# Splitting the edge-feature load on the sync queue into two loads and pacing them against the scatter-adds

A Trainium2 kernel in raw Bass, reviewed for correctness before it was run.

## The reference

~~~python
import numpy as np
import jax
import jax.numpy as jnp
def _softmax(x, axis=-1):
    return jax.nn.softmax(x, axis=axis)
def _gelu(x):
    return jax.nn.gelu(x, approximate=True)
def _silu(x):
    return jax.nn.silu(x)
def _sigmoid(x):
    return jax.nn.sigmoid(x)
def _layernorm(x, axis=-1, eps=1e-05):
    m = jnp.mean(x, axis=axis, keepdims=True)
    v = jnp.var(x, axis=axis, keepdims=True)
    return (x - m) / jnp.sqrt(v + eps)
def _scatter_add(tgt, idx, src, axis=0):
    return tgt.at[idx].add(src)
def _segment_sum(src, seg, n):
    return jax.ops.segment_sum(src, seg, n)
kernel_name = 'mk_gnn_resnorm_d1_gnn_r32_399ebe'
def setup_inputs(seed: int=0):
    np.random.seed(seed)
    _w = jnp.asarray
    def _rec_inputs():
        import jax
        import jax.numpy as jnp
        _gk = jax.random.key(seed)
        x = -1.686e-05 + 1 * jax.random.normal(jax.random.fold_in(_gk, 1), (50000, 160), jnp.float32)
        src = jax.random.randint(jax.random.fold_in(_gk, 2), (50000,), 0, 50000, jnp.int32)
        dst = jnp.minimum((50000 * jax.random.uniform(jax.random.fold_in(_gk, 3), (50000,)) ** 2.0).astype(jnp.int32), 49999)
        _o = jnp.argsort(dst, stable=True)
        src = src[_o]
        dst = dst[_o]
        edge_attr_32 = 0.000196303 + 1.00016 * jax.random.normal(jax.random.fold_in(_gk, 11), (50000, 32), jnp.float32)
        node_vec1 = -0.00915711 + 0.999674 * jax.random.normal(jax.random.fold_in(_gk, 13), (50000, 1), jnp.float32)
        return (x, src, dst, edge_attr_32, node_vec1)
    x, src, dst, edge_attr_32, node_vec1 = _rec_inputs()
    def _L0_gnn_setup():
        import jax, jax.numpy as jnp
        import numpy as np
        MUL0_N, MUL1_N = (64, 32)
        MUL0_E, MUL1_E = (8, 8)
        MUL0_H, MUL1_H = (64, 32)
        N_NODES, N_EDGES = (50000, 25000)
        D_NODE = MUL0_N + 3 * MUL1_N
        D_EDGE = MUL0_E + 3 * MUL1_E
        D_HID = MUL0_H + 3 * MUL1_H
        def _split(x, mul0, mul1):
            s = x[..., :mul0]
            v = x[..., mul0:].reshape(x.shape[0], mul1, 3)
            return (s, v)
        def fctp_messages(x, e, W1, W2, W3, W4):
            xs, xv = _split(x, MUL0_N, MUL1_N)
            es, ev = _split(e, MUL0_E, MUL1_E)
            inv_sqrt2 = 1.0 / np.sqrt(2.0)
            s1 = jnp.einsum('ea,eb,abc->ec', xs, es, W1) * (1.0 / np.sqrt(MUL0_N * MUL0_E))
            s2 = jnp.einsum('eai,ebi,abc->ec', xv, ev, W2) * (1.0 / (np.sqrt(3.0) * np.sqrt(MUL1_N * MUL1_E)))
            out_s = (s1 + s2) * inv_sqrt2
            v1 = jnp.einsum('ea,ebi,abc->eci', xs, ev, W3) * (1.0 / np.sqrt(MUL0_N * MUL1_E))
            v2 = jnp.einsum('eai,eb,abc->eci', xv, es, W4) * (1.0 / np.sqrt(MUL1_N * MUL0_E))
            out_v = (v1 + v2) * inv_sqrt2
            return jnp.concatenate([out_s, out_v.reshape(out_v.shape[0], -1)], axis=-1)
        key = jax.random.key(seed)
        ks = jax.random.split(key, 12)
        node_features = jax.random.normal(ks[0], (N_NODES, D_NODE), dtype=jnp.float32)
        edge_index = jax.random.randint(ks[1], (2, N_EDGES), 0, N_NODES, dtype=jnp.int64)
        edge_attr_tensor = jax.random.normal(ks[2], (N_EDGES, D_EDGE), dtype=jnp.float32)
        node_attr_scalar_raw = jax.random.normal(ks[3], (N_NODES, 1), dtype=jnp.float32)
        W1 = jax.random.normal(ks[4], (MUL0_N, MUL0_E, MUL0_H), dtype=jnp.float32)
        W2 = jax.random.normal(ks[5], (MUL1_N, MUL1_E, MUL0_H), dtype=jnp.float32)
        W3 = jax.random.normal(ks[6], (MUL0_N, MUL1_E, MUL1_H), dtype=jnp.float32)
        W4 = jax.random.normal(ks[7], (MUL1_N, MUL0_E, MUL1_H), dtype=jnp.float32)
        Wm = jax.random.normal(ks[8], (D_HID, D_HID), dtype=jnp.float32) / np.sqrt(D_HID)
        bm = jnp.zeros((D_HID,), dtype=jnp.float32)
        Wu = jax.random.normal(ks[9], (D_NODE + D_HID, D_NODE), dtype=jnp.float32) / np.sqrt(D_NODE + D_HID)
        bu = jnp.zeros((D_NODE,), dtype=jnp.float32)
        return {'node_features': node_features, 'edge_index': edge_index, 'edge_attr_tensor': edge_attr_tensor, 'node_attr_scalar_raw': node_attr_scalar_raw, 'W1': W1, 'W2': W2, 'W3': W3, 'W4': W4, 'Wm': Wm, 'bm': bm, 'Wu': Wu, 'bu': bu}
    _L0_gnn_all = _L0_gnn_setup()
    _L0_gnn_in = {k: v for k, v in _L0_gnn_all.items() if k in ('W1', 'W2', 'W3', 'W4', 'Wm', 'bm', 'Wu', 'bu')}
    del _L0_gnn_all
    return {'x': x, 'src': src, 'dst': dst, 'edge_attr_32': edge_attr_32, 'node_vec1': node_vec1, 'L0_gnn_W1': _L0_gnn_in['W1'], 'L0_gnn_W2': _L0_gnn_in['W2'], 'L0_gnn_W3': _L0_gnn_in['W3'], 'L0_gnn_W4': _L0_gnn_in['W4'], 'L0_gnn_Wm': _L0_gnn_in['Wm'], 'L0_gnn_bm': _L0_gnn_in['bm'], 'L0_gnn_Wu': _L0_gnn_in['Wu'], 'L0_gnn_bu': _L0_gnn_in['bu']}
def reference(x, src, dst, edge_attr_32, node_vec1, L0_gnn_W1, L0_gnn_W2, L0_gnn_W3, L0_gnn_W4, L0_gnn_Wm, L0_gnn_bm, L0_gnn_Wu, L0_gnn_bu):
    import jax
    import jax.numpy as jnp
    def _L0_gnn_ref(node_features, edge_index, edge_attr_tensor, node_attr_scalar_raw, W1, W2, W3, W4, Wm, bm, Wu, bu):
        import jax, jax.numpy as jnp
        import numpy as np
        MUL0_N, MUL1_N = (64, 32)
        MUL0_E, MUL1_E = (8, 8)
        MUL0_H, MUL1_H = (64, 32)
        N_NODES, N_EDGES = (50000, 25000)
        D_NODE = MUL0_N + 3 * MUL1_N
        D_EDGE = MUL0_E + 3 * MUL1_E
        D_HID = MUL0_H + 3 * MUL1_H
        def _split(x, mul0, mul1):
            s = x[..., :mul0]
            v = x[..., mul0:].reshape(x.shape[0], mul1, 3)
            return (s, v)
        def fctp_messages(x, e, W1, W2, W3, W4):
            xs, xv = _split(x, MUL0_N, MUL1_N)
            es, ev = _split(e, MUL0_E, MUL1_E)
            inv_sqrt2 = 1.0 / np.sqrt(2.0)
            s1 = jnp.einsum('ea,eb,abc->ec', xs, es, W1) * (1.0 / np.sqrt(MUL0_N * MUL0_E))
            s2 = jnp.einsum('eai,ebi,abc->ec', xv, ev, W2) * (1.0 / (np.sqrt(3.0) * np.sqrt(MUL1_N * MUL1_E)))
            out_s = (s1 + s2) * inv_sqrt2
            v1 = jnp.einsum('ea,ebi,abc->eci', xs, ev, W3) * (1.0 / np.sqrt(MUL0_N * MUL1_E))
            v2 = jnp.einsum('eai,eb,abc->eci', xv, es, W4) * (1.0 / np.sqrt(MUL1_N * MUL0_E))
            out_v = (v1 + v2) * inv_sqrt2
            return jnp.concatenate([out_s, out_v.reshape(out_v.shape[0], -1)], axis=-1)
        row, col = (edge_index[0], edge_index[1])
        tp = fctp_messages(node_features[col], edge_attr_tensor, W1, W2, W3, W4)
        messages = tp @ Wm + bm
        agg = jax.ops.segment_sum(messages, row, num_segments=N_NODES)
        upd = jnp.concatenate([node_features, agg], axis=-1) @ Wu + bu
        return node_features + upd
    edge_index = jnp.stack([src, dst])
    x = _layernorm(x + _L0_gnn_ref(x, edge_index, edge_attr_32, node_vec1, L0_gnn_W1, L0_gnn_W2, L0_gnn_W3, L0_gnn_W4, L0_gnn_Wm, L0_gnn_bm, L0_gnn_Wu, L0_gnn_bu), axis=-1)
    return x
_drawn_inputs = setup_inputs
def setup_inputs(seed=0):
    import zlib
    import numpy as np
    out = dict(_drawn_inputs(seed))
    spreads = {'L0_gnn_bm': (0.0, 0.1), 'L0_gnn_bu': (0.0, 0.1)}
    factors = {}
    for name, (base, spread) in spreads.items():
        noise = np.random.default_rng([zlib.crc32(name.encode()), seed]).standard_normal(out[name].shape)
        drawn = base * np.exp(spread * noise) if base else spread * noise
        out[name] = jnp.asarray(drawn.astype(out[name].dtype))
    for name, factor in factors.items():
        out[name] = (out[name] * factor).astype(out[name].dtype)
    return out
~~~

## The kernel before

This version passed the check below.

~~~python
import itertools
from contextlib import ExitStack
import concourse.bass as bass
from concourse import mybir
F32 = mybir.dt.float32
BF16 = mybir.dt.bfloat16
I32 = mybir.dt.int32
U32 = mybir.dt.uint32
ALU = mybir.AluOpType
ACT = mybir.ActivationFunctionType
P = 128
TILES = 4
M1 = 4
NODES_A = 8
GN = P * NODES_A
AHEAD = 16
AGG_BUFS = 3
Y_BUFS = 5
GE = P * TILES
D = 160
NS, NV, DE = 64, 32, 32
ET = 10
NPROD = 22
USES = 6
ROUNDS = 8
XW = 224
MW = D + 1
SET_ROWS = 8
EPS = 1e-5
PACKED = {"ident": P, "eye4": NV, "sum": NV, "trash": TILES, "dup": 2, "w1": 4 * NS, "w2": 2 * NS, "w3": P,
          "w4": 2 * NV, "wux_a": D, "wux_b": D}
def shift(group, by, m=M1):
    j, u = group
    return j + (u + by) // m, (u + by) % m
def number(group, m=M1):
    return group[0] * m + group[1]
def at_least(group, least, m=M1):
    return not isinstance(group[0], int) or number(group, m) >= least
def run_slots(engine, slot, first, last, loop_from, loop_to, m=M1):
    assert loop_from % m == 0 and loop_to % m == 0
    for s in range(first, loop_from):
        slot((s // m, s % m))
    with engine.Fori(loop_from // m, loop_to // m) as j:
        for u in range(m):
            slot((j, u))
    for s in range(loop_to, last):
        slot((s // m, s % m))
def build(nc, x, x_rows, x_t, dst_idx, src_idx, src_row, e_rep, packed, packed_first, bu, out):
    n_nodes = x.shape[0]
    n_groups = dst_idx.shape[0]
    n_rows = (n_nodes + 2 * P + 1 + P - 1) // P * P
    full = n_nodes // GN
    rest = (n_nodes - full * GN) // NODES_A
    n_out = full + (rest > 0)
    assert rest * NODES_A + full * GN == n_nodes and n_out > AHEAD
    agg = nc.dram_tensor("agg", [n_rows, D], F32, kind="Internal").ap()
    with ExitStack() as ctx:
        def sb(name, shape, dt=F32):
            return ctx.enter_context(nc.sbuf_tensor(name, shape, dt))
        def two(name, shape, dt=F32):
            return [sb(f"{name}{u}", shape, dt) for u in range(2)]
        def four(name, shape, dt=F32):
            return [sb(f"{name}{u}", shape, dt) for u in range(M1)]
        def sem(name):
            return ctx.enter_context(nc.semaphore(name))
        packed_sb = sb("packed_sb", [P, sum(PACKED.values())])
        at = dict(zip(PACKED, itertools.accumulate([0, *PACKED.values()])))
        part = lambda name: packed_sb[:, at[name]:at[name] + PACKED[name]]
        ident_sb, eye4_sb, sum_sb = part("ident"), part("eye4"), part("sum")
        trash_sb, dup_sb = part("trash"), part("dup")
        w1_sb = part("w1").rearrange("p (t c) -> p t c", t=4)
        w2_sb = part("w2").rearrange("p (t c) -> p t c", t=2)
        w3_sb = part("w3")
        w4_sb = part("w4").rearrange("p (t c) -> p t c", t=2)
        wux_a, wux_b = part("wux_a"), part("wux_b")
        taken_bf = sb("taken_bf", [P, 1], BF16)
        wc_s = sb("wc_s", [P, D])
        wc_v = sb("wc_v", [97, D])
        start_rows = sb("start_rows", [P, SET_ROWS * D])
        dst_sb = four("dst_sb", [P, TILES], I32)
        src_sb = four("src_sb", [P, TILES], I32)
        row_sb = four("row_sb", [P, GE], I32)
        e_sb = two("e_sb", [P, ET, GE])
        xg = two("xg", [P, TILES, XW])
        spread = sb("spread", [P, TILES, 3 * P])
        A_sb = two("A_sb", [P, GE])
        prod = two("prod", [P, NPROD, GE])
        S_sb = two("S_sb", [P, GE])
        V_sb = two("V_sb", [97, GE])
        neg_src = two("neg_src", [P, TILES])
        apart = sb("apart", [P, TILES, 2 * P])
        same = two("same", [P, TILES, 2 * P])
        met = two("met", [P, 2, P], BF16)
        msg = two("msg", [P, TILES, MW])
        summed = four("summed", [P, 2, 2 * MW])
        moved = sb("moved", [P, TILES])
        row_idx = four("row_idx", [P, TILES], I32)
        stage = prod[0][:, :, :].rearrange("p n e -> p (n e)")
        wm_a, wm_b = stage[:, 0:225], stage[0:32, 225:450]
        wu2_a, wu2_b = stage[:, 450:610], stage[0:32, 610:770]
        nodes = prod[0][:, :, :].rearrange("p n e -> p (n e)")
        NB = GN * D // P
        an = [nodes[:, b * NB:(b + 1) * NB] for b in range(AGG_BUFS)]
        yn = [nodes[:, (AGG_BUFS + b) * NB:(AGG_BUFS + b + 1) * NB] for b in range(Y_BUFS)]
        homes = [prod[1][:, :, :], e_sb[0][:, :, :], e_sb[1][:, :, :]]
        xT = [home.rearrange("p n e -> p (n e)")[:, b * NB:(b + 1) * NB]
              for home, count in zip(homes, (8, 4, 4)) for b in range(count)]
        assert len(xT) == AHEAD
        stats = two("stats", [P, NODES_A, 6])
        mv = two("mv", [P, NODES_A, 2])
        eps_sb = sb("eps_sb", [P, 1])
        std = two("std", [P, NODES_A])
        rstd = two("rstd", [P, NODES_A])
        shift_n = two("shift_n", [P, NODES_A])
        ps = ctx.enter_context(nc.psum_tensor("ps", [P, 8, 512], F32))
        M_BANK, S_BANK, V_BANK, T_BANK = 0, 2, 3, 4
        msg_ps = ps[:, M_BANK:M_BANK + 2, 0:2 * MW]
        def t_bank(g, k):
            return T_BANK + (g[1] * USES + k) % 4
        consts_in = sem("consts_in")
        start_rows_in = sem("start_rows_in")
        start_rows_set = sem("start_rows_set")
        table_set = [sem(f"table_set{u}") for u in range(6)]
        dst_in = [sem(f"dst_in{u}") for u in range(M1)]
        src_in = [sem(f"src_in{u}") for u in range(M1)]
        es_in = [sem(f"es_in{u}") for u in range(M1)]
        ev_in = [sem(f"ev_in{u}") for u in range(M1)]
        x_gathered = [sem(f"x_gathered{u}") for u in range(M1)]
        scattered = sem("scattered")
        xT_in = [sem(f"xT_in{b}") for b in range(AHEAD)]
        agg_in = [sem(f"agg_in{b}") for b in range(AGG_BUFS)]
        nodes_out = [sem(f"nodes_out{b}") for b in range(Y_BUFS)]
        pool_passed = sem("pool_passed")
        sp_passed = sem("sp_passed")
        wc_ready = sem("wc_ready")
        t_ready = sem("t_ready")
        rounds = sem("rounds")
        msg_ready = sem("msg_ready")
        summed_ready = sem("summed_ready")
        upd_ready = sem("upd_ready")
        scaled = sem("scaled")
        x_spread = sem("x_spread")
        A_copied = sem("A_copied")
        S_copied = sem("S_copied")
        V_copied = sem("V_copied")
        negated = sem("negated")
        apart_done = sem("apart_done")
        same_done = sem("same_done")
        msg_copied = sem("msg_copied")
        summed_copied = sem("summed_copied")
        std_done = sem("std_done")
        normed = sem("normed")
        setup_done = sem("setup_done")
        wc_copied = sem("wc_copied")
        multiplied = sem("multiplied")
        parts_added = sem("parts_added")
        idx_step = sem("idx_step")
        added = sem("added")
        stats_done = sem("stats_done")
        mv_done = sem("mv_done")
        dve_passed = sem("dve_passed")
        rstd_step = sem("rstd_step")
        CONSTS = 2
        PIECES = (n_rows // P + SET_ROWS - 1) // SET_ROWS
        PIECES_OUT = 6
        DVE_SETUP = 9
        def hold(engine, passed):
            engine.sem_inc(passed, 1)
        block = ctx.enter_context(nc.Block())
        @block.sync
        def _(sp):
            def load_e(g):
                if at_least(g, 2):
                    sp.wait_ge(multiplied, number(g) * USES - 2 * USES + 4)
                sp.dma_start(e_sb[g[1] % 2][:, 0:4, :], e_rep[number(g), :, 0:4, :].unsqueeze(0).to_broadcast([32, 4, 4, GE])
                             ).then_inc(es_in[g[1]], 16)
                if at_least(g, 2):
                    sp.wait_ge(multiplied, number(g) * USES - 2 * USES + 6)
                sp.dma_start(e_sb[g[1] % 2][:, 4:ET, :], e_rep[number(g), :, 4:ET, :].unsqueeze(0).to_broadcast([32, 4, ET - 4, GE])
                             ).then_inc(ev_in[g[1]], 16)
            def load_dst(g):
                if at_least(g, 4):
                    sp.wait_ge(x_gathered[g[1]], g[0] * 64)
                sp.dma_start(dst_sb[g[1]][:, :], dst_idx[number(g), :, :]).then_inc(dst_in[g[1]], 16)
            def load_src(g):
                if at_least(g, 4):
                    sp.wait_ge(idx_step, number(g) * 2 - 6)
                    hold(sp, sp_passed)
                    sp.wait_ge(apart_done, number(g) - 3)
                sp.dma_start(src_sb[g[1]][:, :], src_idx[number(g), :, :]).then_inc(src_in[g[1]], 16)
                sp.dma_start(row_sb[g[1]][:, :], src_row[number(g), :, :].to_broadcast([P, GE])).then_inc(src_in[g[1]], 16)
            def start_table(k):
                if k >= PIECES_OUT:
                    sp.wait_ge(table_set[k % PIECES_OUT], 16 * (k // PIECES_OUT))
                cols = slice(k * SET_ROWS * D, min((k + 1) * SET_ROWS, n_rows // P) * D)
                sp.dma_start(agg.rearrange("(p r) d -> p (r d)", p=P)[:, cols],
                             start_rows[:, 0:cols.stop - cols.start]).then_inc(table_set[k % PIECES_OUT], 16)
            def slot(s):
                live = lambda d: not isinstance(s[0], int) or 0 <= number(s) + d < n_groups
                if live(4):
                    load_dst(shift(s, 4))
                if live(1):
                    load_src(shift(s, 1))
                if live(2):
                    load_e(shift(s, 2))
                if isinstance(s[0], int) and number(s) < 4:
                    for k in range(PIECES * (number(s) + 4) // 8, PIECES * (number(s) + 5) // 8):
                        start_table(k)
            sp.dma_start(start_rows[:, 0:D], bu.to_broadcast([P, D])).then_inc(start_rows_in, 16)
            for b in range(4):
                load_dst((0, b))
            load_e((0, 0))
            load_src((0, 0))
            sp.wait_ge(start_rows_set, 1)
            for k in range(PIECES // 8):
                start_table(k)
            load_e((0, 1))
            for k in range(PIECES // 8, PIECES // 2):
                start_table(k)
            run_slots(sp, slot, 0, n_groups, 8, (n_groups - 4) // M1 * M1)
            def load_xT(n):
                if n >= AHEAD:
                    sp.wait_ge(upd_ready, n - AHEAD + 1)
                sp.dma_start(xT[n % AHEAD], x_t[n, :, :]).then_inc(xT_in[n % AHEAD], 16)
            def load_agg(n):
                if n >= AGG_BUFS:
                    sp.wait_ge(added, n - AGG_BUFS + 1)
                parts = rest if n == full else P
                sp.dma_start(an[n % AGG_BUFS][0:parts, :],
                             agg[n * GN:n * GN + parts * NODES_A, :].rearrange("(p s) d -> p (s d)", s=NODES_A)
                             ).then_inc(agg_in[n % AGG_BUFS], 16)
            sp.wait_ge(rounds, ROUNDS * n_groups)
            for n in range(AHEAD):
                load_xT(n)
            sp.wait_ge(scattered, 16 * TILES * n_groups)
            def ahead(n):
                return min(AHEAD + (n_out - AHEAD) * n // (n_out - 4), n_out)
            for n in range(n_out):
                load_agg(n)
                for m in range(ahead(max(n - 1, 0)), ahead(n)):
                    load_xT(m)
        @block.gpsimd
        def _(pool):
            def gather(g, q):
                if q == 0:
                    pool.wait_ge(dst_in[g[1]], g[0] * 16 + 16)
                    if at_least(g, 2):
                        pool.wait_ge(t_ready, number(g) * USES - 2 * USES + 1)
                        pool.wait_ge(x_spread, number(g) - 1)
                    hold(pool, pool_passed)
                nc.gpsimd.indirect_dma_start(
                    xg[g[1] % 2][:, q, :], None, x_rows,
                    bass.IndirectOffsetOnAxis(dst_sb[g[1]][:, q:q + 1].bitcast(U32), 0)
                ).then_inc(x_gathered[g[1]], 16)
            def scatter(g, q):
                if q == 0:
                    pool.wait_ge(summed_copied, number(g) + 1)
                    pool.wait_ge(idx_step, number(g) * 2 + 2)
                if q % 2 == 0:
                    if at_least(g, 1) or q:
                        pool.wait_ge(scattered, number(g) * 64 + q * 16)
                    else:
                        for u in range(PIECES_OUT):
                            pool.wait_ge(table_set[u], 16 * ((PIECES - u + PIECES_OUT - 1) // PIECES_OUT))
                    hold(pool, pool_passed)
                nc.gpsimd.indirect_dma_start(
                    agg, bass.IndirectOffsetOnAxis(row_idx[g[1]][:, q:q + 1].bitcast(U32), 0),
                    summed[g[1]][:, q // 2, q % 2 * MW:q % 2 * MW + D], None, compute_op=ALU.add).then_inc(scattered, 16)
            def slot(s):
                live = lambda d: not isinstance(s[0], int) or 0 <= number(s) + d < n_groups
                for pair in range(2):
                    if live(2):
                        gather(shift(s, 2), 2 * pair)
                        gather(shift(s, 2), 2 * pair + 1)
                    if live(-3):
                        scatter(shift(s, -3), 2 * pair)
                        scatter(shift(s, -3), 2 * pair + 1)
            run_slots(pool, slot, -2, n_groups + 3, 8, (n_groups - 2) // M1 * M1)
            for n in range(n_out):
                parts = rest if n == full else P
                pool.wait_ge(normed, n + 1)
                hold(pool, pool_passed)
                pool.dma_start(out[n * GN:n * GN + parts * NODES_A, :].rearrange("(p s) d -> p (s d)", s=NODES_A),
                               yn[n % Y_BUFS][0:parts, :]).then_inc(nodes_out[n % Y_BUFS], 16)
            for b in range(Y_BUFS):
                pool.wait_ge(nodes_out[b], 16 * ((n_out - b + Y_BUFS - 1) // Y_BUFS))
        @block.scalar
        def _(act):
            act.dma_start(stage[:, 0:770], packed_first).then_inc(consts_in, 16)
            act.dma_start(packed_sb[:, :], packed).then_inc(consts_in, 16)
            act.wait_ge(consts_in, 16 * CONSTS)
            half = 0.5 ** 0.5
            nc.scalar.mul(w1_sb[:, :, :], w1_sb[:, :, :], half / (64 * 8) ** 0.5).then_inc(scaled, 1)
            nc.scalar.mul(w2_sb[:, :, :], w2_sb[:, :, :], half / (3 * 32 * 8) ** 0.5).then_inc(scaled, 1)
            nc.scalar.mul(w3_sb[:, :], w3_sb[:, :], half / (64 * 8) ** 0.5).then_inc(scaled, 1)
            nc.scalar.mul(w4_sb[:, :, :], w4_sb[:, :, :], half / (32 * 8) ** 0.5).then_inc(scaled, 1)
            def spread_x(g):
                act.wait_ge(x_gathered[g[1]], g[0] * 64 + 64)
                if at_least(g, 1):
                    act.wait_ge(t_ready, number(g) * USES - USES + 4)
                nc.scalar.activation(spread[:, :, :].rearrange("p q (c r) -> p q c r", r=4),
                                     xg[g[1] % 2][:, :, P:XW].unsqueeze(3).to_broadcast([P, TILES, 3 * NV, 4]),
                                     ACT.Copy).then_inc(x_spread, 1)
            def copy_A(g):
                act.wait_ge(t_ready, number(g) * USES + 1)
                nc.scalar.activation(A_sb[g[1] % 2][:, :], ps[:, t_bank(g, 0), :], ACT.Copy).then_inc(A_copied, 1)
            def copy_S(g):
                act.wait_ge(rounds, number(g) * ROUNDS + ROUNDS)
                if at_least(g, 2):
                    act.wait_ge(msg_ready, number(g) - 1)
                nc.scalar.activation(S_sb[g[1] % 2][:, :], ps[:, S_BANK, :], ACT.Copy).then_inc(S_copied, 1)
            def copy_V(g):
                act.wait_ge(rounds, number(g) * ROUNDS + ROUNDS)
                nc.scalar.activation(V_sb[g[1] % 2][0:96, :], ps[0:96, V_BANK, :], ACT.Copy).then_inc(V_copied, 1)
            def negate(g):
                act.wait_ge(src_in[g[1]], g[0] * 32 + 32)
                if at_least(g, 2):
                    act.wait_ge(apart_done, number(g) - 1)
                nc.scalar.activation(neg_src[g[1] % 2][:, :], src_sb[g[1]][:, :], ACT.Copy, scale=-1.0).then_inc(negated, 1)
            def find_apart(g):
                act.wait_ge(negated, number(g) + 1)
                if at_least(g, 1):
                    act.wait_ge(same_done, number(g) * 2)
                for q in range(TILES):
                    pair = row_sb[g[1]][:, q // 2 * 2 * P:q // 2 * 2 * P + 2 * P]
                    last = nc.scalar.activation(apart[:, q, :], pair, ACT.Abs, bias=neg_src[g[1] % 2][:, q:q + 1])
                last.then_inc(apart_done, 1)
            def find_same(g):
                act.wait_ge(apart_done, number(g) + 1)
                if at_least(g, 2):
                    act.wait_ge(summed_ready, number(g) - 1)
                nc.scalar.activation(same[g[1] % 2][:, :, :], apart[:, :, :], ACT.Relu, bias=1.0,
                                     scale=-1.0).then_inc(same_done, 1)
                nc.scalar.activation(met[g[1] % 2][:, :, :], apart[:, 0:TILES:2, P:2 * P], ACT.Relu, bias=1.0,
                                     scale=-1.0).then_inc(same_done, 1)
            def copy_msg(g):
                act.wait_ge(msg_ready, number(g) + 1)
                if at_least(g, 2):
                    act.wait_ge(summed_ready, number(g) - 1)
                nc.scalar.activation(msg[g[1] % 2][:, :, 0:D].rearrange("p (a b) d -> p a b d", a=2),
                                     msg_ps.rearrange("p a (b d) -> p a b d", b=2)[:, :, :, 0:D],
                                     ACT.Copy).then_inc(msg_copied, 1)
            def copy_summed(g):
                act.wait_ge(summed_ready, number(g) + 1)
                if at_least(g, 4):
                    act.wait_ge(scattered, number(g) * 64 - 192)
                nc.scalar.activation(summed[g[1]][:, :, :], msg_ps, ACT.Copy).then_inc(summed_copied, 1)
            def slot(s):
                live = lambda d: not isinstance(s[0], int) or 0 <= number(s) + d < n_groups
                if live(-2):
                    copy_S(shift(s, -2))
                    copy_V(shift(s, -2))
                    find_apart(shift(s, -2))
                if live(1):
                    spread_x(shift(s, 1))
                if live(-2):
                    find_same(shift(s, -2))
                    copy_msg(shift(s, -2))
                if live(-1):
                    negate(shift(s, -1))
                if live(1):
                    copy_A(shift(s, 1))
                if live(-2):
                    copy_summed(shift(s, -2))
            run_slots(act, slot, -1, n_groups + 2, 8, (n_groups - 1) // M1 * M1)
            def normalize(n):
                parts, y, v = rest if n == full else P, yn[n % Y_BUFS], n % 2
                act.wait_ge(rstd_step, n * 2 + 2)
                for q in range(NODES_A):
                    cols = slice(q * D, (q + 1) * D)
                    last = nc.scalar.activation(y[0:parts, cols], y[0:parts, cols], ACT.Identity,
                                                bias=shift_n[v][0:parts, q:q + 1], scale=rstd[v][0:parts, q:q + 1])
                last.then_inc(normed, 1)
            def root(n):
                parts, v = rest if n == full else P, n % 2
                act.wait_ge(mv_done, (n + 1) * NODES_A)
                if n >= 2:
                    act.wait_ge(rstd_step, n * 2 - 2)
                nc.scalar.activation(std[v][0:parts], mv[v][0:parts, :, 1], ACT.Sqrt,
                                     bias=eps_sb[0:parts, :]).then_inc(std_done, 1)
            for n in range(n_out):
                if n:
                    normalize(n - 1)
                root(n)
            normalize(n_out - 1)
        @block.vector
        def _(dve):
            nc.vector.memset(taken_bf[:, :], 2.0 ** 104).then_inc(setup_done, 1)
            dve.wait_ge(start_rows_in, 16)
            nc.vector.tensor_copy(start_rows[:, D:SET_ROWS * D].rearrange("p (r d) -> p r d", d=D),
                                  start_rows[:, 0:D].unsqueeze(1).to_broadcast([P, SET_ROWS - 1, D])
                                  ).then_inc(start_rows_set, 1)
            nc.vector.memset(eps_sb[:, :], EPS).then_inc(setup_done, 1)
            for u in range(2):
                nc.vector.memset(V_sb[u][96:97, :], 1.0).then_inc(setup_done, 1)
            dve.wait_ge(consts_in, 16 * CONSTS)
            for u in range(2):
                nc.vector.tensor_copy(msg[u][:, :, D], dup_sb[:, 0:1].to_broadcast([P, TILES])).then_inc(setup_done, 1)
            nc.vector.scalar_tensor_tensor(wux_a[:, 0:P], ident_sb[:, :], 2.0, wux_a[:, 0:P],
                                           ALU.mult, ALU.add).then_inc(setup_done, 1)
            nc.vector.scalar_tensor_tensor(wux_b[:, P:D], eye4_sb[:, :], 2.0, wux_b[:, P:D],
                                           ALU.mult, ALU.add).then_inc(setup_done, 1)
            dve.wait_ge(wc_ready, 1)
            nc.vector.tensor_copy(wc_s[:, :], ps[:, M_BANK, 0:D]).then_inc(wc_copied, 1)
            nc.vector.tensor_copy(wc_v[:, :], ps[0:97, M_BANK + 1, 0:D]).then_inc(wc_copied, 1)
            dve.wait_ge(setup_done, DVE_SETUP - 1)
            nc.vector.memset(moved[:, :], 0.0).then_inc(setup_done, 1)
            def times_xs(g):
                dve.wait_ge(A_copied, number(g) + 1)
                dve.wait_ge(es_in[g[1]], g[0] * 16 + 16)
                if at_least(g, 2):
                    dve.wait_ge(rounds, number(g) * ROUNDS - 2 * ROUNDS + 4)
                nc.vector.tensor_tensor(prod[g[1] % 2][:, 0:4, :],
                                        ps[:, t_bank(g, 0), :].unsqueeze(1).to_broadcast([P, 4, GE]),
                                        e_sb[g[1] % 2][:, 0:4, :], ALU.mult).then_inc(multiplied, 1)
            def times_xv(g, i):
                dve.wait_ge(t_ready, number(g) * USES + 2 + i)
                if i == 0:
                    dve.wait_ge(ev_in[g[1]], g[0] * 16 + 16)
                    if at_least(g, 2):
                        dve.wait_ge(rounds, number(g) * ROUNDS - ROUNDS)
                edge = e_sb[g[1] % 2][:, 0:6 + 2 * i, :] if i == 0 else e_sb[g[1] % 2][:, 0:ET, :]
                pairs = edge.rearrange("p (a b) e -> p a (b e)", b=2)
                nc.vector.tensor_tensor(prod[g[1] % 2][:, 4 + 4 * i:8 + 4 * i, :].rearrange("p (a b) e -> p a b e", b=2),
                                        ps[:, t_bank(g, 1 + i), :].unsqueeze(1).unsqueeze(1).to_broadcast([P, 2, 2, GE]),
                                        pairs[:, 0:3 + i:2 + i, :].rearrange("p a (b e) -> p a b e", b=2),
                                        ALU.mult).then_inc(multiplied, 1)
            def times_y(g):
                dve.wait_ge(t_ready, number(g) * USES + 6)
                first = t_bank(g, 4)
                nc.vector.tensor_tensor(prod[g[1] % 2][:, 16:22, :].rearrange("p (f i) e -> p f i e", f=2),
                                        ps[:, first:first + 2, :].unsqueeze(2).to_broadcast([P, 2, 3, GE]),
                                        e_sb[g[1] % 2][:, 4:ET, :].rearrange("p (i f) e -> p f i e", f=2),
                                        ALU.mult).then_inc(multiplied, 2)
            def add_parts(g):
                dve.wait_ge(multiplied, number(g) * USES + 3)
                total = prod[g[1] % 2][:, 6:8, :]
                nc.vector.tensor_tensor(total, total, prod[g[1] % 2][:, 10:12, :], ALU.add).then_inc(parts_added, 1)
            def rows(g, step):
                n = number(g)
                if step == 0:
                    dve.wait_ge(summed_copied, n + 1)
                    if at_least(g, 1):
                        dve.wait_ge(idx_step, n * 2)
                    nc.vector.scalar_tensor_tensor(moved[:, :].rearrange("p (a b) -> p a b", a=2),
                                                   summed[g[1]][:, :, D:2 * MW:MW], dup_sb[:, 1:2],
                                                   trash_sb[:, :].rearrange("p (a b) -> p a b", a=2),
                                                   ALU.is_ge, ALU.mult).then_inc(idx_step, 1)
                    return
                dve.wait_ge(idx_step, n * 2 + 1)
                dve.wait_ge(src_in[g[1]], g[0] * 32 + 32)
                if at_least(g, 4):
                    dve.wait_ge(scattered, n * 64 - 192)
                nc.vector.tensor_tensor(row_idx[g[1]][:, :], moved[:, :], src_sb[g[1]][:, :],
                                        ALU.max).then_inc(idx_step, 1)
            dve.wait_ge(setup_done, DVE_SETUP)
            def slot(s):
                live = lambda d: not isinstance(s[0], int) or 0 <= number(s) + d < n_groups
                if live(0):
                    times_xs(s)
                if live(-3):
                    rows(shift(s, -3), 0)
                    rows(shift(s, -3), 1)
                if live(0):
                    times_xv(s, 0)
                    times_xv(s, 1)
                    add_parts(s)
                    times_xv(s, 2)
                    times_y(s)
            run_slots(dve, slot, 0, n_groups + 3, 8, n_groups // M1 * M1)
            def add_agg(n):
                parts, b = rest if n == full else P, 4 * (n % 2)
                dve.wait_ge(upd_ready, n + 1)
                dve.wait_ge(agg_in[n % AGG_BUFS], 16 * (n // AGG_BUFS) + 16)
                if n >= Y_BUFS:
                    dve.wait_ge(nodes_out[n % Y_BUFS], 16 * (n // Y_BUFS))
                nc.vector.tensor_tensor(yn[n % Y_BUFS][0:parts].rearrange("p (a e) -> p a e", a=4),
                                        ps[0:parts, b:b + 4, 0:2 * D],
                                        an[n % AGG_BUFS][0:parts].rearrange("p (a e) -> p a e", a=4),
                                        ALU.add).then_inc(added, 1)
            def scale_and_shift(n):
                parts, v = rest if n == full else P, n % 2
                dve.wait_ge(std_done, n + 1)
                if n >= 2:
                    dve.wait_ge(normed, n - 1)
                nc.vector.reciprocal(rstd[v][0:parts], std[v][0:parts]).then_inc(rstd_step, 1)
                dve.wait_ge(rstd_step, n * 2 + 1)
                nc.vector.scalar_tensor_tensor(shift_n[v][0:parts], mv[v][0:parts, :, 0], -1.0,
                                               rstd[v][0:parts], ALU.mult, ALU.mult).then_inc(rstd_step, 1)
            def moments(n):
                parts, v, y = rest if n == full else P, n % 2, yn[n % Y_BUFS]
                dve.wait_ge(added, n + 1)
                for q in range(NODES_A):
                    nc.vector.bn_stats(stats[v][0:parts, q, :], y[0:parts, q * D:(q + 1) * D]).then_inc(stats_done, 1)
                if n >= 2:
                    dve.wait_ge(rstd_step, n * 2 - 2)
                for q in range(NODES_A):
                    dve.wait_ge(stats_done, n * NODES_A + q + 1)
                    nc.vector.bn_aggr(mv[v][0:parts, q, :], stats[v][0:parts, q, :]).then_inc(mv_done, 1)
            for n in range(n_out):
                add_agg(n)
                if n:
                    scale_and_shift(n - 1)
                moments(n)
            scale_and_shift(n_out - 1)
        @block.tensor
        def _(pe):
            pe.wait_ge(consts_in, 16 * CONSTS)
            nc.tensor.matmul(ps[:, M_BANK, 0:D], wm_a[:, 0:P], wu2_a, start=True, stop=False)
            nc.tensor.matmul(ps[:, M_BANK, 0:D], wm_b[:, 0:P], wu2_b, start=False, stop=True)
            nc.tensor.matmul(ps[0:97, M_BANK + 1, 0:D], wm_a[:, P:225], wu2_a, start=True, stop=False)
            nc.tensor.matmul(ps[0:97, M_BANK + 1, 0:D], wm_b[:, P:225], wu2_b, start=False,
                             stop=True).then_inc(wc_ready, 1)
            pe.wait_ge(wc_copied, 2)
            pe.wait_ge(setup_done, DVE_SETUP)
            pe.wait_ge(scaled, 4)
            def bank_free(g, k):
                if not isinstance(g[0], int) or number(g) * USES + k >= 4:
                    pe.wait_ge(multiplied, number(g) * USES + k - 3)
            def transpose_xs(g):
                pe.wait_ge(x_gathered[g[1]], g[0] * 64 + 64)
                bank_free(g, 0)
                for q in range(TILES):
                    last = nc.tensor.transpose(ps[:, t_bank(g, 0), q * P:(q + 1) * P], xg[g[1] % 2][:, q, 0:P],
                                               ident_sb[:, :])
                last.then_inc(t_ready, 1)
            def transpose_xv(g, i):
                pe.wait_ge(x_spread, number(g) + 1)
                bank_free(g, 1 + i)
                for q in range(TILES):
                    last = nc.tensor.transpose(ps[:, t_bank(g, 1 + i), q * P:(q + 1) * P],
                                               spread[:, q, i * P:(i + 1) * P], ident_sb[:, :])
                last.then_inc(t_ready, 1)
            def times_w3(g):
                pe.wait_ge(A_copied, number(g) + 1)
                bank_free(g, 5)
                for f in range(2):
                    nc.tensor.matmul(ps[:, t_bank(g, 4 + f), :], w3_sb[64 * f:64 * f + 64, :],
                                     A_sb[g[1] % 2][64 * f:64 * f + 64, :], start=True, stop=True).then_inc(t_ready, 1)
            def vectors(g, i, tile, w, start=False, stop=False):
                return nc.tensor.matmul(ps[32 * i:32 * i + 32, V_BANK, :], w, prod[g[1] % 2][:, tile, :],
                                        start=start, stop=stop)
            def scalars(g, quarter, k, half, start=False, stop=False):
                tile = (0, 1, 2, 3, 6, 7, 14, 15)[k]
                w = w1_sb[:, k, :] if k < 4 else w2_sb[:, k % 2, :]
                return nc.tensor.matmul(ps[32 * quarter:32 * quarter + 32, S_BANK, :], w[:, 32 * half:32 * half + 32],
                                        prod[g[1] % 2][:, tile, :], start=start, stop=stop)
            def round_w1(g):
                pe.wait_ge(multiplied, number(g) * USES + 1)
                if at_least(g, 1):
                    pe.wait_ge(S_copied, number(g))
                for quarter in range(3):
                    scalars(g, quarter, quarter, 1, start=True)
                scalars(g, 3, 0, 0, start=True).then_inc(rounds, 1)
            def round_w4(g, f):
                if f == 0:
                    pe.wait_ge(multiplied, number(g) * USES + 4)
                    if at_least(g, 1):
                        pe.wait_ge(V_copied, number(g))
                for i in range(3):
                    vectors(g, i, 4 + 4 * i + f, w4_sb[:, f, :], start=f == 0)
                scalars(g, 3, 1 + f, 0).then_inc(rounds, 1)
            def round_w2(g):
                pe.wait_ge(parts_added, number(g) + 1)
                for quarter in range(3):
                    scalars(g, quarter, 3 + quarter, 1, stop=quarter == 2)
                scalars(g, 3, 3, 0).then_inc(rounds, 1)
            def round_y(g, f):
                if f == 0:
                    pe.wait_ge(multiplied, number(g) * USES + 6)
                for i in range(3):
                    vectors(g, i, 16 + 3 * f + i, sum_sb[:, :], stop=f == 1)
                scalars(g, 3, 4 + f, 0).then_inc(rounds, 1)
            def round_rest(g):
                scalars(g, 0, 6, 1, stop=True)
                scalars(g, 1, 7, 1, stop=True)
                scalars(g, 3, 6, 0).then_inc(rounds, 1)
                scalars(g, 3, 7, 0, stop=True).then_inc(rounds, 1)
            def messages(g):
                pe.wait_ge(S_copied, number(g) + 1)
                pe.wait_ge(V_copied, number(g) + 1)
                if at_least(g, 1):
                    pe.wait_ge(summed_copied, number(g))
                for q in range(TILES):
                    to = msg_ps[:, q // 2, q % 2 * MW:q % 2 * MW + D]
                    nc.tensor.matmul(to, S_sb[g[1] % 2][:, q * P:(q + 1) * P], wc_s[:, :], start=True, stop=False)
                    last = nc.tensor.matmul(to, V_sb[g[1] % 2][:, q * P:(q + 1) * P], wc_v[:, :], start=False, stop=True)
                last.then_inc(msg_ready, 1)
            def sum_same(g):
                pe.wait_ge(msg_copied, number(g) + 1)
                pe.wait_ge(same_done, number(g) * 2 + 2)
                eq, m = same[g[1] % 2], msg[g[1] % 2]
                for pair in range(2):
                    a, b = 2 * pair, 2 * pair + 1
                    nc.tensor.matmul(msg_ps[:, pair, 0:MW], eq[:, a, 0:P], m[:, a, :], start=True, stop=False)
                    nc.tensor.matmul(msg_ps[:, pair, 0:D], eq[:, b, 0:P], m[:, b, 0:D], start=False, stop=True)
                    nc.tensor.matmul(msg_ps[:, pair, MW:2 * MW], eq[:, b, P:2 * P], m[:, b, :], start=True, stop=False)
                    last = nc.tensor.matmul(msg_ps[:, pair, 2 * MW - 1:2 * MW], met[g[1] % 2][:, pair, :], taken_bf[:, :],
                                            start=False, stop=True)
                last.then_inc(summed_ready, 1)
            def slot(s):
                live = lambda d: not isinstance(s[0], int) or 0 <= number(s) + d < n_groups
                before, two_before, after = shift(s, -1), shift(s, -2), shift(s, 1)
                if live(0):
                    transpose_xv(s, 1)
                    transpose_xv(s, 2)
                if live(-1):
                    round_w1(before)
                    round_w4(before, 0)
                if live(-2):
                    messages(two_before)
                if live(0):
                    times_w3(s)
                if live(-1):
                    round_w4(before, 1)
                if live(1):
                    transpose_xs(after)
                if live(-1):
                    round_w2(before)
                if live(1):
                    transpose_xv(after, 0)
                if live(-2):
                    sum_same(two_before)
                if live(-1):
                    round_y(before, 0)
                    round_y(before, 1)
                    round_rest(before)
            run_slots(pe, slot, -1, n_groups + 2, 8, (n_groups - 1) // M1 * M1)
            pe.wait_ge(summed_copied, n_groups)
            for n in range(n_out):
                pe.wait_ge(xT_in[n % AHEAD], 16 * (n // AHEAD) + 16)
                if n >= 2:
                    pe.wait_ge(added, n - 1)
                for half in range(2):
                    for r in range(4):
                        to = ps[:, 4 * (n % 2) + r, half * D:(half + 1) * D]
                        q = 2 * r + half
                        nc.tensor.matmul(to, xT[n % AHEAD][:, q * P:(q + 1) * P], wux_a[:, :], start=True, stop=False)
                    for r in range(4):
                        to = ps[:, 4 * (n % 2) + r, half * D:(half + 1) * D]
                        rows, cols = slice(32 * r, 32 * r + 32), slice(GN + half * P, GN + half * P + P)
                        last = nc.tensor.matmul(to, xT[n % AHEAD][rows, cols], wux_b[rows, :], start=False, stop=True)
                last.then_inc(upd_ready, 1)
def component(tile, r):
    return 4 * (r >= 2) + (tile + 2 * (r & 1)) % 4
def constants(n_nodes):
    import numpy as np
    r = np.arange(P)
    sum_select = (r[:, None] // 4 == np.arange(NV)[None, :]).astype(np.float32)
    weight = 3.0 ** (64 - r)
    trash = n_nodes + 1 + r[:, None] + P * (np.arange(TILES)[None, :] % 2)
    return {"ident": np.eye(P, dtype=np.float32), "eye4": np.tile(np.eye(NV, dtype=np.float32), (4, 1)),
            "sum": sum_select, "dup": np.stack([weight, 2 * weight], 1).astype(np.float32),
            "trash": trash.astype(np.float32)}
def kernel(x, src, dst, edge_attr_32, node_vec1, L0_gnn_W1, L0_gnn_W2, L0_gnn_W3, L0_gnn_W4,
           L0_gnn_Wm, L0_gnn_bm, L0_gnn_Wu, L0_gnn_bu):
    import numpy as np
    import concourse.bacc as bacc
    from concourse.bass_utils import run_bass_kernel_spmd
    x, src, dst, e = (np.asarray(a) for a in (x, src, dst, edge_attr_32))
    W1, W2, W3, W4, Wm, bm, Wu, bu = (np.asarray(a) for a in (
        L0_gnn_W1, L0_gnn_W2, L0_gnn_W3, L0_gnn_W4, L0_gnn_Wm, L0_gnn_bm, L0_gnn_Wu, L0_gnn_bu))
    n_nodes, n_edges = x.shape[0], src.shape[0]
    groups = (n_edges + GE - 1) // GE
    pad = groups * GE - n_edges
    src_p = np.concatenate([src, np.full(pad, n_nodes, src.dtype)])
    dst_p = np.concatenate([dst, np.zeros(pad, dst.dtype)])
    e_p = np.concatenate([e, np.zeros((pad, DE), e.dtype)])
    vec = 64 + 3 * np.arange(NV)[None, :] + np.arange(3)[:, None]
    rows = np.concatenate([Wm[32:64]] * 3 + [Wm[0:32], Wm[vec.reshape(-1)], bm[None, :]])
    ahead = (np.arange(NS) + 2) % NS
    cols = np.concatenate([np.arange(NS), ahead, vec.reshape(-1)])
    es = np.array([[component(t, r) for t in range(4)] for r in range(4)])
    ev = np.array([[8 + 3 * (4 * f + r) + i for i in range(3) for f in range(2)] for r in range(4)])
    e_t = e_p.reshape(groups, P, TILES, DE).transpose(0, 3, 2, 1).reshape(groups, DE, GE)
    p = np.arange(P)
    xs_of = np.concatenate([np.arange(NS), ahead])
    node_groups = (n_nodes + GN - 1) // GN
    x_p = np.concatenate([x, np.zeros((node_groups * GN - n_nodes, D), x.dtype)]
                         ).reshape(node_groups, P, 4, 2, D)
    parts = {
        "w1": np.stack([W1[xs_of, es[p % 4, t]] for t in range(4)], 1),
        "w2": np.stack([W2[p // 4, 4 * f + p % 4] for f in range(2)], 1),
        "w3": np.concatenate([W3[:, 0:4].transpose(0, 2, 1).reshape(NS, P),
                              W3[ahead][:, 4:8].transpose(0, 2, 1).reshape(NS, P)]),
        "w4": np.stack([W4[p // 4, es[p % 4, f]] for f in range(2)], 1),
        "wux_a": Wu[:P], "wux_b": np.tile(Wu[P:D], (4, 1)),
        **constants(n_nodes),
    }
    wm_t = rows.T
    low = lambda a: np.concatenate([a, np.zeros((P - a.shape[0], a.shape[1]), a.dtype)])
    arrays = {
        "x": x,
        "x_rows": x[:, cols],
        "x_t": np.concatenate([
            x_p[..., :P].transpose(0, 4, 2, 3, 1).reshape(node_groups, P, GN),
            x_p[..., P:].transpose(0, 2, 4, 3, 1).reshape(node_groups, P, 2 * P)], axis=2),
        "dst_idx": dst_p.reshape(groups, P, TILES),
        "src_idx": src_p.reshape(groups, P, TILES),
        "src_row": src_p.reshape(groups, P, TILES).transpose(0, 2, 1).reshape(groups, 1, GE),
        "e_rep": e_t[:, np.concatenate([es, ev], 1), :],
        "packed": np.concatenate([parts[name].reshape(P, PACKED[name]) for name in PACKED], 1),
        "packed_first": np.concatenate([wm_t[:P], low(wm_t[P:]), Wu[D:D + P], low(Wu[D + P:])], 1),
        "bu": bu.reshape(1, D),
    }
    nc = bacc.Bacc("TRN2", target_bir_lowering=False, num_devices=1)
    feeds, aps = {}, []
    for name, a in arrays.items():
        a = np.ascontiguousarray(a)
        feeds[f"in_{name}"] = a
        aps.append(nc.dram_tensor(f"in_{name}", a.shape, mybir.dt.from_np(a.dtype), kind="ExternalInput").ap())
    out = nc.dram_tensor("out", [n_nodes, D], F32, kind="ExternalOutput").ap()
    build(nc, *aps, out)
    result = run_bass_kernel_spmd(nc, [feeds], core_ids=[0])
    return result.results[0]["out"]
~~~

## The change

The change splits `load_e` into `load_es` (tiles 0:4) and `load_ev` (tiles 4:10). `load_ev` for group g now goes out one slot later than `load_es` for the same group. In steady state each load also waits until the scatter-adds of an older group have reached a given point, so the large replicated edge loads interleave with the indirect scatters instead of crowding the shared DMA engines. The waits only pace the loads, and the buffers and arithmetic are unchanged.

~~~diff
--- before.py
+++ after.py
@@ -168,15 +168,24 @@
             engine.sem_inc(passed, 1)
         block = ctx.enter_context(nc.Block())
         @block.sync
         def _(sp):
-            def load_e(g):
+            def load_es(g):
                 if at_least(g, 2):
                     sp.wait_ge(multiplied, number(g) * USES - 2 * USES + 4)
+                    hold(sp, sp_passed)
+                if at_least(g, 10):
+                    sp.wait_ge(scattered, number(g) * 64 - 5 * 64 + 48)
+                    hold(sp, sp_passed)
                 sp.dma_start(e_sb[g[1] % 2][:, 0:4, :], e_rep[number(g), :, 0:4, :].unsqueeze(0).to_broadcast([32, 4, 4, GE])
                              ).then_inc(es_in[g[1]], 16)
+            def load_ev(g):
                 if at_least(g, 2):
                     sp.wait_ge(multiplied, number(g) * USES - 2 * USES + 6)
+                    hold(sp, sp_passed)
+                if at_least(g, 9):
+                    sp.wait_ge(scattered, number(g) * 64 - 4 * 64 + 16)
+                    hold(sp, sp_passed)
                 sp.dma_start(e_sb[g[1] % 2][:, 4:ET, :], e_rep[number(g), :, 4:ET, :].unsqueeze(0).to_broadcast([32, 4, ET - 4, GE])
                              ).then_inc(ev_in[g[1]], 16)
             def load_dst(g):
                 if at_least(g, 4):
@@ -200,22 +209,26 @@
                 if live(4):
                     load_dst(shift(s, 4))
                 if live(1):
                     load_src(shift(s, 1))
+                if live(1) and at_least(s, 1):
+                    load_ev(shift(s, 1))
                 if live(2):
-                    load_e(shift(s, 2))
+                    load_es(shift(s, 2))
                 if isinstance(s[0], int) and number(s) < 4:
                     for k in range(PIECES * (number(s) + 4) // 8, PIECES * (number(s) + 5) // 8):
                         start_table(k)
             sp.dma_start(start_rows[:, 0:D], bu.to_broadcast([P, D])).then_inc(start_rows_in, 16)
             for b in range(4):
                 load_dst((0, b))
-            load_e((0, 0))
+            load_es((0, 0))
+            load_ev((0, 0))
             load_src((0, 0))
             sp.wait_ge(start_rows_set, 1)
             for k in range(PIECES // 8):
                 start_table(k)
-            load_e((0, 1))
+            load_es((0, 1))
+            load_ev((0, 1))
             for k in range(PIECES // 8, PIECES // 2):
                 start_table(k)
             run_slots(sp, slot, 0, n_groups, 8, (n_groups - 4) // M1 * M1)
             def load_xT(n):
~~~

## The check

The check is the build for the chip, then a run in the instruction-level simulator with its race detector on. The run must end, and the outputs must be finite and agree with the reference within bounds. The ways it can end:

A. it passes
B. a data race: two accesses to the same memory (SBUF, PSUM or DRAM) that nothing orders, a PSUM bank conflict among them
C. a semaphore race: a wait that different increments can meet, or an increment or clear that is not ordered with a wait and can change what the wait sees
D. deadlock or hang: instructions wait on each other for ever, whether the build finds the cycle, the simulator stops, or the run times out
E. NaN or inf turns up in an output or on the way
F. wrong values: finite, but they differ from the reference by more than the check allows
G. a read of memory that was never written or still holds another tile's data, or an access out of bounds
H. the build refuses the kernel: no space, an operand or instruction that the hardware rules do not allow, or a check of the builder such as low-precision accumulation
I. the chip stops the program with an error

## The review, before the run

**Coverage of the loads.** There are 98 groups. The prologue loads es and ev of groups 0 and 1. Slot s then issues `load_ev(shift(s, 1))` for s >= 1 and `load_es(shift(s, 2))`, so ev covers 2..97 and es covers 2..97, each once. The Fori runs slots 8..91. Its smallest groups are ev 9 and es 10, which match `at_least(g, 9)` and `at_least(g, 10)`. Static and symbolic slots therefore agree.

**Reuse of `e_sb`.** `load_es(g)` overwrites tiles 0:4 after `multiplied >= 6(g-2)+4`. `times_xs` and the three `times_xv` of g-2 are done by then, and `times_y` reads only 4:ET. `load_ev(g)` waits for 6(g-2)+6, after `times_y`. Both bounds are as before, so this is safe.

**`es_in` and `ev_in`.** Each has four semaphores with at most one load in flight on each, because the reload of a residue follows the DVE's use of the older group. Safe.

**`hold`.** Nothing waits on `sp_passed`, and only SP increments it. A wait, a hold and then a DMA is the pattern the pool queue already uses. Safe.

**Deadlock, `load_ev(g)` in SP slot g-1.**
- It needs the first scatter of g-4, issued in pool slot g-1.
- That scatter needs `summed_copied >= g-3`, from ACT slot g-2.
- It also needs `idx_step >= 2(g-4)+2`, from DVE slot g-1 right after `times_xs(g-1)`.
- These rest on es(g-1) and ev(g-2), both issued in SP slot g-3, and on dst(g+1), also from slot g-3.
- `load_src(g)`, just ahead on SP, already waits for the same `idx_step`.

**Deadlock, `load_es(g)` in SP slot g-2.** It needs scatters of g-5 from pool slot g-2. Those depend on `rows(g-5)` early in DVE slot g-2, on `copy_summed(g-5)` in ACT slot g-3, and on dst(g) from SP slot g-4. No cycle exists. The largest targets, 92·64+48 and 93·64+16, are below the final 6272.

**Tail.** `load_xT` reuses `e_sb` after `rounds` reaches its final value, which implies every edge load has landed and been read. Shapes, dtypes and numerics are untouched.

**`scattered` thresholds: the least trusted place.** The pool waits only at `q % 2 == 0`, then issues two indirect DMAs back to back. Each has `.then_inc(scattered, 16)`, and nothing orders one completion against the other. Every earlier wait on this semaphore sits on a pair boundary: `number(g) * 64 + q * 16` with q of 0 or 2, `number(g) * 64 - 192`, and the final total.

The new waits fall inside a pair:
- `scattered >= number(g) * 64 - 4 * 64 + 16`. For `load_ev(9)` in slot 8 this is 336 = 5·64+16. The pool passes 320 and launches q=0 and q=1 of group 5, and either completion lifts 320 to 336.
- `scattered >= number(g) * 64 - 5 * 64 + 48`. For `load_es(10)` in the same slot this is 368 = 5·64+48. The pool passes 352 and launches q=2 and q=3, and again either one meets it.

The wait therefore does not identify which scatter has finished. The Trainium skill's DMA page says DMAs through one queue do not complete in order. It also says two in-flight DMAs sharing a semaphore can fill a count jointly, so sharing a queue does not rescue this.

The rest of the kernel keeps to the opposite discipline. `table_set` has six semaphores, `nodes_out` has one per buffer, and `src_in` and `x_gathered` are waited on only at full totals.

No data depends on the two new waits, since `multiplied` protects `e_sb`. Wrong values or a memory race are therefore unlikely. A detector that checks which increment meets a wait has a real ambiguity to report in the first loop slot. The remaining chance of a pass rests on the simulator treating same-queue completions as ordered.

Chances: A 24%, B 3%, C 66%, D 4%, E 0.5%, F 1%, G 0.5%, H 0.5%, I 0.5%.

Forecast: C

## The result

The version failed with a semaphore race.

~~~text
SemaphoreRace: SP (I-297) waits for semaphore $129 scattered >= 336, which can be met by Pool (I-949) (incremented it to 240), Pool (I-952) (incremented it to 256), Pool (I-969) (incremented it to 272), Pool (I-972) (incremented it to 288), Pool (I-983) (incremented it to 304), Pool (I-986) (incremented it to 320), Pool (I-1036) (incremented it to 336) and also by Pool (I-949) (incremented it to 240), Pool (I-952) (incremented it to 256), Pool (I-969) (incremented it to 272), Pool (I-972) (incremented it to 288), Pool (I-983) (incremented it to 304), Pool (I-986) (incremented it to 320), Pool (I-1039) (incremented it to 352): on hardware the wait may pass after either.
~~~

## The repair

A later version passed the same check. Against the failing version:

~~~diff
--- before.py
+++ after.py
@@ -126,7 +126,8 @@
         es_in = [sem(f"es_in{u}") for u in range(M1)]
         ev_in = [sem(f"ev_in{u}") for u in range(M1)]
         x_gathered = [sem(f"x_gathered{u}") for u in range(M1)]
-        scattered = sem("scattered")
+        scattered_a = sem("scattered_a")
+        scattered_b = sem("scattered_b")
         xT_in = [sem(f"xT_in{b}") for b in range(AHEAD)]
         agg_in = [sem(f"agg_in{b}") for b in range(AGG_BUFS)]
         nodes_out = [sem(f"nodes_out{b}") for b in range(Y_BUFS)]
@@ -174,7 +175,7 @@
                     sp.wait_ge(multiplied, number(g) * USES - 2 * USES + 4)
                     hold(sp, sp_passed)
                 if at_least(g, 10):
-                    sp.wait_ge(scattered, number(g) * 64 - 5 * 64 + 48)
+                    sp.wait_ge(scattered_a, number(g) * 32 - 5 * 32 + 32)
                     hold(sp, sp_passed)
                 sp.dma_start(e_sb[g[1] % 2][:, 0:4, :], e_rep[number(g), :, 0:4, :].unsqueeze(0).to_broadcast([32, 4, 4, GE])
                              ).then_inc(es_in[g[1]], 16)
@@ -183,7 +184,7 @@
                     sp.wait_ge(multiplied, number(g) * USES - 2 * USES + 6)
                     hold(sp, sp_passed)
                 if at_least(g, 9):
-                    sp.wait_ge(scattered, number(g) * 64 - 4 * 64 + 16)
+                    sp.wait_ge(scattered_a, number(g) * 32 - 4 * 32 + 16)
                     hold(sp, sp_passed)
                 sp.dma_start(e_sb[g[1] % 2][:, 4:ET, :], e_rep[number(g), :, 4:ET, :].unsqueeze(0).to_broadcast([32, 4, ET - 4, GE])
                              ).then_inc(ev_in[g[1]], 16)
@@ -245,7 +246,8 @@
             sp.wait_ge(rounds, ROUNDS * n_groups)
             for n in range(AHEAD):
                 load_xT(n)
-            sp.wait_ge(scattered, 16 * TILES * n_groups)
+            sp.wait_ge(scattered_a, 32 * n_groups)
+            sp.wait_ge(scattered_b, 32 * n_groups)
             def ahead(n):
                 return min(AHEAD + (n_out - AHEAD) * n // (n_out - 4), n_out)
             for n in range(n_out):
@@ -271,14 +273,16 @@
                     pool.wait_ge(idx_step, number(g) * 2 + 2)
                 if q % 2 == 0:
                     if at_least(g, 1) or q:
-                        pool.wait_ge(scattered, number(g) * 64 + q * 16)
+                        pool.wait_ge(scattered_a, number(g) * 32 + q * 8)
+                        pool.wait_ge(scattered_b, number(g) * 32 + q * 8)
                     else:
                         for u in range(PIECES_OUT):
                             pool.wait_ge(table_set[u], 16 * ((PIECES - u + PIECES_OUT - 1) // PIECES_OUT))
                     hold(pool, pool_passed)
                 nc.gpsimd.indirect_dma_start(
                     agg, bass.IndirectOffsetOnAxis(row_idx[g[1]][:, q:q + 1].bitcast(U32), 0),
-                    summed[g[1]][:, q // 2, q % 2 * MW:q % 2 * MW + D], None, compute_op=ALU.add).then_inc(scattered, 16)
+                    summed[g[1]][:, q // 2, q % 2 * MW:q % 2 * MW + D], None, compute_op=ALU.add
+                ).then_inc(scattered_b if q % 2 else scattered_a, 16)
             def slot(s):
                 live = lambda d: not isinstance(s[0], int) or 0 <= number(s) + d < n_groups
                 for pair in range(2):
@@ -356,7 +360,8 @@
             def copy_summed(g):
                 act.wait_ge(summed_ready, number(g) + 1)
                 if at_least(g, 4):
-                    act.wait_ge(scattered, number(g) * 64 - 192)
+                    act.wait_ge(scattered_a, number(g) * 32 - 96)
+                    act.wait_ge(scattered_b, number(g) * 32 - 96)
                 nc.scalar.activation(summed[g[1]][:, :, :], msg_ps, ACT.Copy).then_inc(summed_copied, 1)
             def slot(s):
                 live = lambda d: not isinstance(s[0], int) or 0 <= number(s) + d < n_groups
@@ -463,7 +468,8 @@
                 dve.wait_ge(idx_step, n * 2 + 1)
                 dve.wait_ge(src_in[g[1]], g[0] * 32 + 32)
                 if at_least(g, 4):
-                    dve.wait_ge(scattered, n * 64 - 192)
+                    dve.wait_ge(scattered_a, n * 32 - 96)
+                    dve.wait_ge(scattered_b, n * 32 - 96)
                 nc.vector.tensor_tensor(row_idx[g[1]][:, :], moved[:, :], src_sb[g[1]][:, :],
                                         ALU.max).then_inc(idx_step, 1)
             dve.wait_ge(setup_done, DVE_SETUP)
~~~

## Why

**The fault.** The pool issues scatters in pairs. In `scatter` the wait `pool.wait_ge(scattered, number(g) * 64 + q * 16)` runs only when `q % 2 == 0`. After it, two indirect DMAs go out, each ending in `.then_inc(scattered, 16)`, and nothing orders one completion against the other. Only a pair boundary of `scattered` (a multiple of 32) therefore says which DMAs have landed.

The change adds two waits that fall inside a pair:
- `sp.wait_ge(scattered, number(g) * 64 - 4 * 64 + 16)` in `load_ev`.
- `sp.wait_ge(scattered, number(g) * 64 - 5 * 64 + 48)` in `load_es`.

**How the message arises.** SP slot 8 is the first slot of its `Fori`. It calls `load_ev(shift(s, 1))`, which is group 9, before `load_es(shift(s, 2))`, which is group 10. For group 9 the target is 9·64 − 256 + 16 = 336.

Each group adds 64, so 320 is the total after groups 0 to 4. The pool passes its wait for 320 and launches q=0 and q=1 of group 5. In the simulated order these bring the semaphore to 336 and 352, which are I-1036 and I-1039 in the message. If q=1 finishes first, it is the one that lifts 320 to 336.

The two sets in the message are alike up to 320. They differ only in their last member, I-1036 or I-1039. Hence "on hardware the wait may pass after either".

By the same arithmetic the `load_es` wait is 10·64 − 320 + 48 = 368 = 352 + 16. That value also lies inside a pair, q=2 and q=3 of group 5. The message names only 336.

**What the repair does.** It splits the semaphore by the parity of q: `.then_inc(scattered_b if q % 2 else scattered_a, 16)`. Before every pair but the first the pool waits on both halves at `number(g) * 32 + q * 8`, so at most one DMA is in flight on each semaphore.

The SP waits move to `scattered_a`:
- Group 9 waits for 9·32 − 128 + 16 = 176 = 5·32 + 16, which only q=0 of group 5 can complete.
- Group 10 waits for 10·32 − 160 + 32 = 192, which only q=2 of group 5 can complete.

These are the scatters that 336 and 368 name in issue order, so the pacing points stay and each wait now identifies one DMA. This is a cure, since the ambiguity itself is gone.

**Lines that only follow the split.** The waits in `copy_summed`, in `rows` and before the aggregate loads were at pair boundaries or the full total. They were unambiguous and are now written as two waits each. They must change because the old semaphore no longer exists, but they did not cause the fault. The `hold` calls and the split into `load_es` and `load_ev` are unchanged by the repair.

**A smaller repair, not run.** Keep one semaphore and move the two SP targets to pair boundaries, for example `+ 32` and `+ 64` in place of `+ 16` and `+ 48`. The kernel before passed with every wait on `scattered` at such a boundary, and with the same pairs in flight. This paces the loads one scatter later.

**Not settled.** Nothing shown explains why the list begins at 240. No run shows whether the 368 wait would have been reported on its own.

## On a chip

By the Trainium skill's DMA page, two in-flight DMAs that share a semaphore can fill its count jointly, so on a chip the wait could pass with either scatter, or neither, fully landed. By the code no data hangs on it: `multiplied` guards `e_sb`, and the kernel before had no such wait, so the expected effect is only an edge load that starts a little early (not run on a chip).

## The review in hindsight

The review was right in both letter and place. The deciding step was to compare the new targets with the step at which the pool synchronises. It noted that the pool waits only at `q % 2 == 0`, that every older wait on `scattered` sits on a pair boundary, and that 336 = 5·64+16 and 368 = 5·64+48 do not. It named the 336 wait of `load_ev(9)`, which is the one in the message.

It also separated the semaphore question from the data question. Because `multiplied` already orders the reuse of `e_sb`, it kept the chances of a memory race and of wrong values low.

It left 24% for a pass, resting on "the simulator treating same-queue completions as ordered". The message shows that the detector does not do so for the two scatters of a pair at this wait.

## What to carry to other kernels

When a change adds a wait on an existing DMA semaphore, list the increments that can be in flight together at that value. The target must be a total that is reached only when all of them have landed. With two DMAs outstanding on one semaphore, a target between them names neither, even if both come from one queue. Wait at the batch boundary, after checking that no DMA of the next batch is issued before that total is met, or give each in-flight DMA its own semaphore; a wait that serves only as pacing is checked like any other.
